# A change to a kernel

A Trainium2 kernel in raw Bass. Each change is traced through the code before it is run; then its result is given, and at the end why.

## The inputs

From the reference program:

~~~python
kernel_name = 'mk_conv_preact_d4_conv_nhwc768_r4_ed9d26'
~~~

The reference program's inputs, by name, type and shape:

~~~text
x: float32 [2, 48, 48, 192]
L0_conv_registers: float32 [16, 192]
L0_conv_qkv_w: float32 [576, 192]
L0_conv_qkv_b: float32 [576]
L0_conv_out_w: float32 [192, 192]
L0_conv_out_b: float32 [192]
L1_conv_in_proj_w: float32 [192, 192]
L1_conv_conv_w: float32 [96, 1, 3, 3]
L1_conv_conv_b: float32 [96]
L1_conv_x_proj_w: float32 [4, 44, 96]
L1_conv_dt_projs_w: float32 [4, 96, 12]
L1_conv_dt_projs_b: float32 [4, 96]
L1_conv_A_logs: float32 [384, 16]
L1_conv_Ds: float32 [384]
L1_conv_out_norm_g: float32 [96]
L1_conv_out_norm_b: float32 [96]
L1_conv_out_proj_w: float32 [192, 96]
L2_conv_in_proj_w: float32 [192, 192]
L2_conv_conv_w: float32 [96, 1, 3, 3]
L2_conv_conv_b: float32 [96]
L2_conv_x_proj_w: float32 [4, 44, 96]
L2_conv_dt_projs_w: float32 [4, 96, 12]
L2_conv_dt_projs_b: float32 [4, 96]
L2_conv_A_logs: float32 [384, 16]
L2_conv_Ds: float32 [384]
L2_conv_out_norm_g: float32 [96]
L2_conv_out_norm_b: float32 [96]
L2_conv_out_proj_w: float32 [192, 96]
L3_conv_qkv_w: float32 [192, 576]
L3_conv_qkv_b: float32 [576]
L3_conv_proj_w: float32 [192, 192]
L3_conv_proj_b: float32 [192]
L3_conv_rel_pos_h: float32 [31, 16]
L3_conv_rel_pos_w: float32 [31, 16]
~~~

## The kernel

This version passes the check below. Parts that the changes do not touch are left out, as marked.

~~~python
from contextlib import ExitStack
import numpy as np
import concourse.bass as bass
from concourse import mybir
F32 = mybir.dt.float32
F16 = mybir.dt.float16
BF16 = mybir.dt.bfloat16
ALU = mybir.AluOpType
ACT = mybir.ActivationFunctionType
AX_X = mybir.AxisListType.X
B, H, W, C = 2, 48, 48, 192
L = H * W
TOK = B * L
CP, CC = 96, 2
NH, HD = 12, 16
HPC = CP // HD
BH = B * NH
GROUPS = 32
GC = C // GROUPS
CH = 512
LCH = [(s, min(CH, L - s)) for s in range(0, L, CH)]
TCH = [(s, CH) for s in range(0, TOK, CH)]
NREG = 16
WIN = 7
PH, PW = 8, 16
NPH, NPW = H // PH, W // PW
NPT = NPH * NPW
KH, KW = PH + WIN - 1, PW + WIN - 1
CUTS = [(0, 5), (5, 5), (10, 4)]
# ... lines 30 to 35 left out
RK = 32
RW = NREL - 1
QROWS = 3 * HD + 2 * RW
KROWS = QROWS + 17
# ... lines 40 to 42 left out
    def __init__(self, eng, sem, base=0):
        self.eng, self.sem, self.base, self.n = eng, sem, base, 0
# ... lines 45 to 48 left out
class Scope:
# ... lines 50 to 58 left out
    def sb(self, name, shape, dtype=F32):
        return self.stack.enter_context(self.nc.sbuf_tensor(f"{self.name}_{name}", shape, dtype))
    def ps(self, name, shape, dtype=F32):
        return self.stack.enter_context(self.nc.psum_tensor(f"{self.name}_{name}", shape, dtype))
    def sem(self, name):
        self.sems.append(self.nc.alloc_semaphore(f"{self.name}_{name}"))
        return self.sems[-1]
    def block(self):
        return self.nc.Block()
def group_norm(nc, name, X, XN, group_mean, load=None):
    with Scope(nc, name) as s:
# ... lines 70 to 73 left out
        spread = s.sb("spread", [CP, CC * B])
# ... lines 75 to 79 left out
        loaded = s.sem("loaded")
        channel_ready, gm_ready, spread_ready, gv_ready = (
            s.sem(n) for n in ("channel", "gm", "spread", "gv"))
# ... lines 83 to 85 left out
        with s.block() as block:
            if load is not None:
                @block.sync
                def _(sp):
                    load(sp, loaded)
            @block.vector
            def _(dve):
# ... lines 93 to 108 left out
                dve.sem_inc(spread_ready, 1)
# ... lines 110 to 123 left out
            def _(pe):
                pe.wait_ge(channel_ready, 1)
                pe.matmul(gm_ps[:, 0:CC * B], group_mean[:, :], mv[:, :, 0], start=True, stop=True)\
                  .then_inc(gm_ready, 1)
                pe.wait_ge(spread_ready, 1)
                pe.matmul(gv_ps[:, 0:CC * B], group_mean[:, :], spread[:], start=True, stop=True)\
                  .then_inc(gv_ready, 1)
            @block.scalar
            def _(act):
                act.wait_ge(var_ready, 1)
                act.activation(sd[:], sd[:], ACT.Sqrt).then_inc(sd_ready, 1)
                act.wait_ge(affine_ready, 1)
                for n, (c, b) in enumerate(parts):
                    if n % 2 == 0:
                        act.activation(XN[:, c, b * L:(b + 1) * L], X[:, c, b * L:(b + 1) * L],
# ... lines 139 to 163 stand in the diff
                        mm = pe.matmul(acc[n % 4][:, 0:w], w_sb[:, k, m * CP:(m + 1) * CP],
                                       OT[:, k, at:at + w], start=k == 0, stop=k == chunks - 1)
                    mm.then_inc(ready, 1)
            @block.vector
            def _(dve):
                for n, (m, at, w) in enumerate(jobs):
                    dve.wait_ge(ready, n + 1)
                    x = X[:, m, at:at + w]
                    if bias_dram is not None:
                        dve.scalar_tensor_tensor(x, acc[n % 4][:, 0:w], b_sb[:, m:m + 1], x,
                                                 ALU.add, ALU.add).then_inc(added, 1)
                    else:
                        dve.tensor_tensor(x, acc[n % 4][:, 0:w], x, ALU.add).then_inc(added, 1)
                dve.wait_ge(added, len(jobs))
def qk_projection(nc, name, XN, wT, bias_dram, homes, regs=None, q_keep=None, early=(),
                  patches=False, copies=2):
    lch = [(at, PH * W) for at in range(0, L, PH * W)] if patches else LCH
    wide = L + (NREG if regs is not None else 0)
    with Scope(nc, name) as s:
# ... lines 183 to 189 left out
        loaded, ready, valued, rounded, split = (
            s.sem(n) for n in ("loaded", "ready", "valued", "rounded", "split"))
        stored = [s.sem(f"stored{i}") for i in range(2)]
        n_loads = 32 + (16 if regs is not None else 0)
        rows = [(q, c, b) for q in range(2) for c in range(CC) for b in range(B)]
        jobs = []
# ... lines 196 to 201 left out
        with s.block() as block:
            @block.sync
            def _(sp):
                sp.dma_start(w_sb[:], wT.rearrange("(k p) n -> p k n", p=CP)[:, :, 0:2 * C]).then_inc(loaded, 16)
                with nc.allow_non_contiguous_dma(reason="a bias column"):
                    sp.dma_start(b_sb[:], bias_dram[0:2 * C].rearrange("(c p) -> p c", p=CP))\
                      .then_inc(loaded, 16)
                if regs is not None:
                    sp.dma_start(r_sb[:], regs.rearrange("(k p) n -> p k n", p=CP)).then_inc(loaded, 16)
                for slot, (q, c, b) in enumerate(rows):
                    for load in early[slot::len(rows)]:
                        load(sp)
                    sp.wait_ge(split, per * (slot + 1))
                    for part, dst in homes(q, c, b):
                        sp.dma_start(dst, (hi, lo)[part][:, slot % 2, 0:wide]).then_inc(stored[slot % 2], 16)
                for x in stored:
                    sp.wait_ge(x, 16 * copies * len(rows) // 2)
            @block.tensor
            def _(pe):
                pe.wait_ge(loaded, n_loads)
                for n, (slot, q, c, b, at, w, is_reg) in enumerate(jobs):
                    if n >= 4:
                        pe.wait_ge(valued, n - 3)
                    for k in range(CC):
                        rhs = r_sb[:, k, :] if is_reg else XN[:, k, b * L + at:b * L + at + w]
                        mm = pe.matmul(acc[n % 4][:, 0:w], w_sb[:, k, q * C + c * CP:q * C + (c + 1) * CP],
                                       rhs, start=k == 0, stop=k == CC - 1)
                    mm.then_inc(ready, 1)
# ... lines 230 to 263 left out
            def _(act):
                for n, (slot, q, c, b, at, w, _) in enumerate(jobs):
                    act.wait_ge(valued, n + 1)
                    if slot >= 2:
                        act.wait_ge(stored[slot % 2], 16 * copies * (slot // 2))
                    act.activation(stored_order(n, hi[:, slot % 2, at:at + w]), home(n, value(n)), ACT.Copy)\
                       .then_inc(rounded, 1)
def v_projection(nc, name, XN, wT, bias_dram, V, regs=None):
    with Scope(nc, name) as s:
# ... lines 273 to 276 left out
        loaded, ready, done = s.sem("loaded"), s.sem("ready"), s.sem("done")
        n_loads = 32 + (16 if regs is not None else 0)
        jobs = [(n, 128) for n in range(TOK // 128)] + ([(TOK // 128, NREG)] if regs is not None else [])
        with s.block() as block:
            @block.sync
            def _(sp):
                sp.dma_start(w_sb[:], wT.rearrange("(k p) n -> p k n", p=CP)[:, :, 2 * C:3 * C]).then_inc(loaded, 16)
                sp.dma_start(bias[:], bias_dram[2 * C:3 * C].rearrange("(a n) -> a n", a=1).to_broadcast([128, C]))\
                  .then_inc(loaded, 16)
                if regs is not None:
                    sp.dma_start(r_sb[:], regs.rearrange("(k p) n -> p k n", p=CP)).then_inc(loaded, 16)
                sp.wait_ge(loaded, n_loads)
            @block.tensor
            def _(pe):
                pe.wait_ge(loaded, n_loads)
                for n, (tile, rows) in enumerate(jobs):
                    if n >= 4:
                        pe.wait_ge(done, n - 3)
                    for k in range(CC):
                        src = XN[:, k, tile * 128:(tile + 1) * 128] if rows == 128 else r_sb[:, k, :]
                        mm = pe.matmul(acc[n % 4][0:rows, 0:C], src, w_sb[:, k, :], start=k == 0, stop=k == CC - 1)
                    mm.then_inc(ready, 1)
            @block.vector
            def _(dve):
                dve.wait_ge(loaded, n_loads)
                for n, (tile, rows) in enumerate(jobs):
                    dve.wait_ge(ready, n + 1)
                    dve.tensor_tensor(V[0:rows, tile, :, 0:HD], acc[n % 4][0:rows, 0:C].rearrange("p (h d) -> p h d", d=HD),
                                      bias[0:rows, :].rearrange("p (h d) -> p h d", d=HD), ALU.add)\
                       .then_inc(done, 1)
                dve.wait_ge(done, len(jobs))
# ... lines 308 to 315 left out
def layer0_attention(nc, parts_dram, V, mask_d, eye_bf_d, eye, o_dram, sum_dram):
    HPB = 4
# ... lines 318 to 320 left out
    QP = NQ // 2
    WKR = WK + NREG
    PQ = PH * PW
    VO = HD + 1
    ROWS = [n * KW + (NREG if k == len(CUTS) - 1 else 0) for k, (_, n) in enumerate(CUTS)]
    LEAD = U
    JB = NH // HPB
    LOADS, STORES = 6 * 16, 8 * 16
    with Scope(nc, "l0a") as s:
# ... lines 330 to 335 left out
        P = s.sb("p", [PQ, 2, 2, WKR])
        PT = s.sb("pt", [128, 4, 2, len(CUTS), PQ])
        OS = [s.sb(f"os{i}", [128, QP, PQ]) for i in range(2)]
# ... lines 339 to 341 left out
        consts, ones_set, cleared = s.sem("consts"), s.sem("ones_set"), s.sem("cleared")
        loaded = [s.sem(f"loaded{i}") for i in range(HPB)]
        v_ready = [s.sem(f"v_ready{i}") for i in range(HPB)]
        stored = [s.sem(f"stored{i}") for i in range(2)]
# ... lines 346 to 348 left out
        def lead(eng, *sems):
            for x in sems:
                eng.sem_inc(x, LEAD)
# ... lines 352 to 357 left out
        with s.block() as block:
            @block.sync
            def _(sp):
                def load_pair(r, pair):
                    for e in (2 * pair, 2 * pair + 1):
                        row = r * (HPB * HD) + e * HD
# ... lines 364 to 389 left out
            def _(pool):
                for e in range(HPB):
                    pool.memset(VH[e][:, :, :, HD:VO], 1.0).then_inc(ones_set, 1)
                with pool.Fori(0, B) as b:
                    with pool.Fori(0, JB) as j:
                        i = pool.snap(b * JB + j)
                        for e in range(HPB):
                            pool.wait_ge(summed, i * NQ + (e // 2 + 1) * QP + LEAD - NQ)
                            for c, rows in enumerate(ROWS):
                                pool.wait_ge(ones_set, HPB)
                                pool.tensor_copy(VH[e][0:rows, :, c, 0:HD].unsqueeze(2),
                                                 V[0:rows, bass.ds(b * NPT, NPT), c, bass.ds(j * HPB + e, 1), :])\
                                    .then_inc(v_ready[e], 1)
# ... lines 403 to 501 left out
def ssm_conv(nc, name, XN, t, pre, U, UT, z_dram, eye):
# ... lines 503 to 505 left out
    with Scope(nc, name) as s:
# ... lines 507 to 517 left out
        loaded, padded, x_ready, placed, z_ready, z_moved, diag_made, taps_summed = (
            s.sem(n) for n in ("loaded", "padded", "x_ready", "placed", "z_ready", "z_moved", "diag_made",
                               "taps_summed"))
# ... lines 521 to 528 left out
        UNIT = 2 * PH
# ... lines 530 to 532 left out
        with s.block() as block:
            @block.sync
            def _(sp):
                sp.dma_start(w_sb[:], t[pre + "in_wT"].rearrange("(k p) n -> p k n", p=CP)).then_inc(loaded, 16)
                sp.dma_start(cw[:], t[pre + "conv_w"]).then_inc(loaded, 16)
                sp.dma_start(cb[:], t[pre + "conv_b"]).then_inc(loaded, 16)
                for n, (b, r) in enumerate(strips):
                    sp.wait_ge(z_moved, n + 1)
                    at = b * L + r * W
                    sp.dma_start(z_dram[:, at:at + STRIP], z[:, n % 2, :]).then_inc(z_stored[n % 2], 16)
                for x in z_stored:
                    sp.wait_ge(x, 16 * n_s // 2)
# ... lines 545 to 573 left out
            def _(pool):
                pool.memset(pad[:], 0.0).then_inc(padded, 1)
# ... lines 576 to 609 left out
            def _(dve):
# ... lines 611 to 615 left out
                for b, r in DVE_UNITS:
                    dve.wait_ge(placed, placed_for(b, r + UNIT))
                    c = image_of(conv[:, b, :])[:, r:r + UNIT, :]
                    for k in range(9):
                        src = pad[:, b, r + k // 3:r + k // 3 + UNIT, k % 3:k % 3 + W]
# ... lines 621 to 632 left out
def ssm_prepare(nc, name, t, pre, U, UT, dt_dram, du_dram, bc_dram, skip_dram):
    LEAD = 4
    with Scope(nc, name) as s:
# ... lines 636 to 648 left out
        loaded = s.sem("loaded")
# ... lines 650 to 657 left out
        stored = {k: s.sem(f"stored_{k}") for k in ("x0", "x1", *parts)}
        skipped, skip_stored, skip_own = s.sem("skipped"), s.sem("skip_stored"), s.sem("skip_own")
        STORES = {"x0": 2 * 16, "x1": 2 * 16, "t": 16, "u": 16}
        ROUNDS = {"x0": B * ND // 2, "x1": B * ND // 2, "t": B * ND, "u": B * ND}
        def lead(eng, *sems):
            for x in sems:
                eng.sem_inc(x, LEAD)
# ... lines 665 to 851 left out
        EYE = s.sb("eye", [DI, DI])
# ... lines 853 to 868 left out
        loaded = [s.sem(f"loaded{i}") for i in range(2)]
# ... lines 870 to 1065 left out
def ssm_gate(nc, name, t, pre, eye, ones_mean, y_dram, skip_dram, z_dram, YG):
# ... lines 1067 to 1069 left out
    with Scope(nc, name) as s:
# ... lines 1071 to 1082 left out
        loaded = [s.sem(f"loaded{b}") for b in range(B)]
# ... lines 1084 to 1089 left out
        jobs = [(b, r * W) for b in range(B) for r in range(0, H, PH)]
# ... lines 1091 to 1097 left out
            def _(sp):
                sp.dma_start(g[:], t[pre + "norm_g"]).then_inc(consts, 16)
                sp.dma_start(bb[:], t[pre + "norm_b"]).then_inc(consts, 16)
                for b in range(B):
                    sp.dma_start(z[:, b, :], z_dram[:, b * L:(b + 1) * L]).then_inc(z_loaded[b], 16)
                for b in range(B):
                    for dst, src in ((y, y_dram[2 * b + 1]), (yt, y_dram[2 * b + 2]), (sk, skip_dram[b])):
                        sp.dma_start(dst[:, b, :], src).then_inc(loaded[b], 16)
# ... lines 1106 to 1182 left out
def rel_terms(nc, name, QF, t, qx_dram, hx_dram):
    RG = 5
    LEAD = 16
    with Scope(nc, name) as s:
# ... lines 1187 to 1191 left out
        loaded, relative, cleared, ready, rounded, split = (
            s.sem(n) for n in ("loaded", "relative", "cleared", "ready", "rounded", "split"))
        stored = [s.sem(f"stored{i}") for i in range(2)]
        rows = [(grp, kind) for grp in range(2) for kind in range(2)]
        NR = len(rows)
        STORES = 16 * 2 * B
        NGR = RW // RG
        jobs = [(r, g) for r in range(NR) for g in range(NGR)]
        J = len(jobs)
        def lead(eng, *sems):
            for x in sems:
                eng.sem_inc(x, LEAD)
# ... lines 1204 to 1214 left out
        with s.block() as block:
            @block.sync
            def _(sp):
                sp.dma_start(table[:], t["l3_rel"][0]).then_inc(loaded, 16)
                sp.dma_start(last[:], t["l3_rel"][1]).then_inc(loaded, 16)
                for c in range(CC):
                    for r, (grp, kind) in enumerate(rows):
                        sp.wait_ge(split, c * J + (r + 1) * NGR + LEAD)
                        for b in range(B):
                            head = c * HPC + b * NH + 3 * grp
                            for part, buf in enumerate((hi, lo)):
                                if kind == 0:
                                    dst = hx_dram[head:head + 3, :, part, :]
                                    src = buf[0][:, b, :]
                                else:
                                    at = 3 * HD + part * RW
                                    dst = qx_dram[head:head + 3, at:at + RW, :]
                                    src = buf[1][3 * (RK - RW):3 * RK, b, :]
                                sp.dma_start(dst.rearrange("e k l -> k e l"), src).then_inc(stored[kind], 16)
                for x in stored:
                    sp.wait_ge(x, STORES * NR // 2 * CC + 1)
            @block.gpsimd
            def _(pool):
                for x in (hi, lo):
                    for b in range(B):
                        pool.memset(image(x[0], b)[:, RW:H, :], 0.0).then_inc(cleared, 1)
                        pool.memset(image(x[1], b)[:, :, RW:W], 0.0).then_inc(cleared, 1)
            @block.tensor
            def _(pe):
                pe.wait_ge(relative, 1)
                lead(pe, ready)
                for c in range(CC):
                    for n, (r, g) in enumerate(jobs):
                        grp, kind = rows[r]
                        q = QF[:, c, :].rearrange("p (b h w) -> p b h w", b=B, w=W)
                        pe.wait_ge(split, c * J + n - 3 + LEAD)
                        for x in range(RG):
                            at = g * RG + x
                            rhs = q[:, :, at, :] if kind == 0 else q[:, :, :, at]
                            lhs = table[:, kind, grp, RW - 1 - at:RW - 1 - at + RK, :].rearrange("p k e -> p (k e)")
                            mm = pe.matmul(acc[n % 4][:, x * B * H:(x + 1) * B * H], lhs, rhs, start=True, stop=True)
                        mm.then_inc(ready, 1)
            @block.scalar
            def _(act):
                lead(act, rounded)
                for x in stored:
                    act.sem_inc(x, 1)
                act.wait_ge(cleared, 4 * B)
                for c in range(CC):
                    for n, (r, g) in enumerate(jobs):
                        kind = rows[r][1]
                        act.wait_ge(ready, c * J + n + 1 + LEAD)
                        if g == 0:
                            act.wait_ge(stored[kind], c * (STORES * NR // 2) + r // 2 * STORES + 1)
                        act.activation(home(n, hi), banked(n), ACT.Copy).then_inc(rounded, 1)
            @block.vector
            def _(dve):
                lead(dve, split)
                dve.wait_ge(loaded, 32)
                dve.tensor_tensor(table[:], table[:], last[:], ALU.subtract).then_inc(relative, 1)
                dve.wait_ge(cleared, 4 * B)
                for c in range(CC):
# ... lines 1277 to 1283 stand in the diff
    KT = L // 128
    NQC = len(LCH)
    PAIRS = KT // 2
    SPH = NQC * PAIRS
    ST = HPB * SPH
    RG = 8 * W
    NRG = L // RG
# ... lines 1291 to 1302 stand in the diff
        VH = [s.sb(f"vh{i}", [128, KT, ONE]) for i in range(HPB)]
        P = s.sb("p", [128, NP, 2, CH])
        MX = s.sb("mx", [128, HPB, KT, NRG])
        M = s.sb("m", [128, KT])
# ... lines 1307 to 1312 stand in the diff
        o_ps = s.ps("o", [128, CH])
        consts, cleared = s.sem("consts"), s.sem("cleared")
# ... lines 1315 to 1321 stand in the diff
        units = []
        for e in range(HPB):
            for x in range(SPH):
                if x == FOLD_AT:
                    units.append(("fold", e - 1))
                units.append(("score", e * SPH + x))
        NU = len(units)
        unit_of = {u: n for n, u in enumerate(units)}
# ... lines 1330 to 1334 left out
        for e in range(HPB):
            for q, (qc, a, n) in enumerate(QUADS):
                last = e * SPH + qc * PAIRS + a + n - 1
# ... lines 1338 to 1353 left out
        def before_loop():
            for h in range(2):
                for slot in range(SPH if h == 0 else AHEAD):
                    for place in range(3):
                        for pos, what in mx_at.get((slot, place), []):
                            if (h, what[0]) != (0, "turn"):
                                yield h * NX + pos + (1 if h == 0 and pos < TURN_AT else 0), h, pos, what
        def variant(g):
            return max(g - (NRG - VAR), 0)
        def lead(eng, *sems):
            for x in sems:
                eng.sem_inc(x, START.get(x, LEAD))
        def load_head(sp, head, buf):
            sp.dma_start(K[buf][0:3 * HD, :], kx_dram[bass.ds(head, 1), :, :].rearrange("a r l -> (a r) l"))\
              .then_inc(loaded[buf], 16)
            for v in range(VAR):
                sp.dma_start(Q[buf][0:QROWS, v, :], qx_dram[bass.ds(head, 1), :, :].rearrange("a r l -> (a r) l"))\
                  .then_inc(loaded[buf], 16)
                sp.dma_start(Q[buf][QROWS:QROWS + 16, v, :],
                             hx_dram[bass.ds(head, 1), v * 8:(v + 1) * 8, :, :].rearrange("a r p l -> (a r p) l"))\
                  .then_inc(loaded[buf], 16)
        def load_shift(sp, buf):
# ... lines 1376 to 1388 stand in the diff
                for i in range(HPB):
                    sp.dma_start(K[i][3 * HD:KROWS, :], t["l3_places"]).then_inc(consts, 16)
                sp.dma_start(SEL[:], t["l3_sel"]).then_inc(consts, 16)
                for h in range(2):
                    load_head(sp, h, h)
                sp.wait_ge(mx_taken, NX + TURN_AT + 1 + LEAD)
                load_shift(sp, 0)
                with sp.Fori(0, NI) as i:
                    for e in range(HPB):
# ... lines 1398 to 1408 stand in the diff
                    sp.wait_ge(shift_loaded[b], SHIFTS * (NI + (1 if b < 1 else 0)))
            @block.gpsimd
            def _(pool):
                for i in range(HPB):
# ... lines 1413 to 1434 stand in the diff
                    out = mx_ps[bank]
                    if what[0] == "turn":
                        pe.transpose(out[0:KT, 0:128], M[:], eye[:, :]).then_inc(mx_made, 1)
                    else:
                        qt, g = divmod(what[1], NRG)
                        rows = KROWS - 1
                        pe.matmul(out[:, 0:RG], Q[h % HPB][0:rows, variant(g), qt * 128:(qt + 1) * 128],
                                  K[h % HPB][0:rows, g * RG:(g + 1) * RG], start=True, stop=True)\
                          .then_inc(mx_made, 1)
                def maxima(i, g, place):
                    for h, pos, what in stream(g, place):
                        if pos == 0:
                            pe.wait_ge(loaded[h % HPB], i * LOADS + (h // HPB + 1) * LOADS)
                        if what[0] == "turn":
                            pe.wait_ge(m_made, i * HPB + (h + LEAD))
                        mx_pass(i * (HPB * NX) + (h * NX + pos), h, (h + pos) % NR, what)
                def score(i, g, y):
                    e, x = divmod(g, SPH)
                    at, w = LCH[x // PAIRS]
                    n = unit_of["score", g]
                    if y == 0:
                        if x == 0:
                            pe.wait_ge(shift_loaded[e], i * SHIFTS + SHIFTS)
# ... lines 1458 to 1463 left out
                def values(i, e, q):
# ... lines 1465 to 1470 left out
                    if a == 0:
                        pe.wait_ge(o_taken, i * (HPB * NQC) + (e * NQC + qc + LEAD))
# ... lines 1473 to 1479 left out
                def fold(i, e, n):
                    pe.wait_ge(exped, i * NU + (n - 1 + LEAD))
                    pe.wait_ge(o_taken, i * (HPB * NQC) + ((e + 1) * NQC + LEAD))
# ... lines 1483 to 1489 left out
                pe.wait_ge(loaded[0], LOADS)
                pe.wait_ge(loaded[1], LOADS)
                for number, h, pos, what in before_loop():
                    if what[0] == "turn":
                        pe.wait_ge(m_made, h + LEAD)
# ... lines 1495 to 1512 left out
            def _(act):
                lead(act, exped, o_taken, out_stored)
                def take_o(i, e, qc):
                    at, w = LCH[qc]
                    act.wait_ge(summed, i * (HPB * NQD) + (e * NQD + (qc + 1) * (NQD // NQC) + LEAD))
                    act.activation(OS[:, at:at + w], o_ps[:, 0:w], ACT.Copy).then_inc(o_taken, 1)
                def take_out(i, e, n):
                    at, w = LCH[-1]
                    act.wait_ge(scored, i * NU + (n + 1 + LEAD))
                    act.wait_ge(out_stored, i * (HPB * STORES) + ((e + 1) * STORES + LEAD))
                    act.activation(OUT[:, 0, :], s_ps[n % 2][:, 0, :], ACT.Copy)
                    act.activation(OUT[0:32, 1, 0:w], s_ps[n % 2][0:32, 1, 0:w], ACT.Copy).then_inc(exped, 1)
                with act.Fori(0, NI) as i:
                    for g in range(ST):
                        e, x = divmod(g, SPH)
                        w = LCH[x // PAIRS][1]
                        if x == FOLD_AT:
# ... lines 1530 to 1532 left out
                        before = quad_of[g - NP] + 1 if g >= NP else quad_of[g - NP + ST] + 1 - HPB * NQD
                        act.wait_ge(summed, i * (HPB * NQD) + (before + LEAD))
                        act.activation(P[:, g % NP, :, 0:w], s_ps[n % 2][:, :, 0:w], ACT.Exp).then_inc(exped, 1)
                        for f, qc in ends_at.get(g, []):
                            take_o(i, f, qc)
                for g in range(2):
                    for f, qc in ends_at.get(g, []):
                        take_o(NI, f, qc)
# ... lines 1541 to 1547 stand in the diff
                        dve.tensor_scalar(M16[:], mx_ps[bank][0:KT, 0:128], -1.0, None, ALU.mult).then_inc(mx_taken, 1)
                    else:
                        qt, g = divmod(what[1], NRG)
                        dve.tensor_reduce(MX[:, h % HPB, qt, g:g + 1], mx_ps[bank][:, 0:RG], AX_X, ALU.max)\
                           .then_inc(mx_taken, 1)
                def join(number, h):
                    dve.wait_ge(mx_taken, number + LEAD)
                    dve.tensor_reduce(M[:], MX[:, h % HPB, :, :], AX_X, ALU.max).then_inc(m_made, 1)
                for number, h, pos, what in before_loop():
                    if h == 1 and pos == JOIN_AT:
                        join(NX, 0)
                    mx_take(number, h, number % NR, what)
                with dve.Fori(0, NI) as i:
                    for g in range(ST):
                        for place in range(3):
                            for h, pos, what in stream(g, place):
                                if pos == JOIN_AT:
                                    join(i * (HPB * NX) + h * NX, h - 1)
# ... lines 1566 to 1571 stand in the diff
        INV = s.sb("inv", [128, BH * L // 128])
        SPREAD = s.sb("spread", [CP, CC, TOK])
        RAW = s.sb("raw", [CP, CC, TOK]) if patches else OT
        sums_loaded, inverted, inv_stored, divided = (s.sem(n) for n in (
            "sums_loaded", "inverted", "inv_stored", "divided"))
        rows = [(c, b) for c in range(CC) for b in range(B)]
        loaded = [s.sem(f"loaded{i}") for i in range(len(rows))]
        spread = [s.sem(f"spread{i}") for i in range(len(rows))]
        flat = lambda d: d[:, :].rearrange("a l -> (a l)").rearrange("(p n) -> p n", p=128)
        with s.block() as block:
            @block.sync
            def _(sp):
                sp.dma_start(SUMS[:], flat(sum_dram)).then_inc(sums_loaded, 16)
                for r, (c, b) in enumerate(rows):
                    for part, src in o_rows(c, b):
                        sp.dma_start(RAW[part, c, b * L:(b + 1) * L], src).then_inc(loaded[r], 16)
                sp.wait_ge(inverted, 1)
                sp.dma_start(flat(inv_dram), INV[:]).then_inc(inv_stored, 16)
                sp.wait_ge(inv_stored, 16)
                for r, (c, b) in enumerate(rows):
                    for h in range(HPC):
                        head = b * NH + c * HPC + h
                        sp.dma_start(SPREAD[h * HD:(h + 1) * HD, c, b * L:(b + 1) * L],
                                     inv_dram[head:head + 1, :].to_broadcast([HD, L])).then_inc(spread[r], 16)
            @block.vector
            def _(dve):
                dve.wait_ge(sums_loaded, 16)
                dve.reciprocal(INV[:], SUMS[:]).then_inc(inverted, 1)
                for r, (c, b) in enumerate(rows):
                    dve.wait_ge(loaded[r], 16 * len(o_rows(c, b)))
                    dve.wait_ge(spread[r], 16 * HPC)
                    strips = NPH if patches else 1
                    for g in range(strips):
                        tokens = slice(b * L + g * (L // strips), b * L + (g + 1) * (L // strips))
                        home, raw, inv = OT[:, c, tokens], RAW[:, c, tokens], SPREAD[:, c, tokens]
                        if patches:
                            home = home.rearrange("p (h x w) -> p x h w", x=NPW, w=PW)
                            raw, inv = (m.rearrange("p (x h w) -> p x h w", x=NPW, w=PW) for m in (raw, inv))
                        dve.tensor_tensor(home, raw, inv, ALU.mult).then_inc(divided, 1)
                dve.wait_ge(divided, len(rows) * (NPH if patches else 1))
def build(nc, t, out):
    with ExitStack() as outer:
        g = Scope(nc, "g")
        outer.enter_context(g)
        X = g.sb("x", [CP, CC, TOK])
        group_mean = g.sb("group_mean", [CP, CP])
        eye = g.sb("eye", [128, 128])
        ones_mean = g.sb("ones_mean", [DI, DI])
        def dram(name, shape, dtype):
            return nc.dram_tensor(name, shape, dtype, kind="Internal").ap()
        def load(sp, sem):
# ... lines 1623 to 1627 left out
            sp.dma_start(eye[:], t["eye"]).then_inc(sem, 16)
            sp.dma_start(ones_mean[:], t["ones_mean"]).then_inc(sem, 16)
        load.total = 16 * (CC * B + 3)
        with Scope(nc, "l0") as s0:
            parts = [[dram(f"l0_{w}{p}", [B * C, LK], F16) for p in range(2)] for w in "qk"]
            v_dram = dram("l0_values", [TOK + 128, C], F32)
            o_dram = dram("l0_out", [B * C, L], F32)
            sum_dram = dram("l0_sums", [BH, L], F32)
            inv_dram = dram("l0_inverses", [BH, L], F32)
            V = s0.sb("v", [110, B * NPT, len(CUTS), NH, HD])
            v_stored, v_loaded = s0.sem("v_stored"), s0.sem("v_loaded")
            def patch_loads():
                def transfer(dst, src):
                    return lambda sp: sp.dma_start(dst.rearrange("p h e -> p (h e)"), src).then_inc(v_loaded, 16)
                loads = []
                reg_at = CUTS[-1][1] * KW
                for b in range(B):
                    for p in range(NPT):
                        _, (kr, kc), _ = window_of(p)
                        for c, (r0, nr) in enumerate(CUTS):
                            src = v_dram[b * L:(b + 1) * L, :].rearrange("(h w) e -> h w e", w=W)
# ... lines 1649 to 1653 left out
            with Scope(nc, "l0n") as sn:
                XN = sn.sb("xn", [CP, CC, TOK])
# ... lines 1656 to 1661 left out
                        def _(sp):
                            half = TOK // 256
                            for k in range(2):
                                sp.dma_start(
                                    v_dram[0:TOK, :].rearrange("(n p) e -> p n e", p=128)[:, k * half:(k + 1) * half, :],
                                    VT[:, k * half:(k + 1) * half, :, :].rearrange("p n h e -> p n (h e)"))\
                                  .then_inc(v_stored, 16)
                            sp.dma_start(v_dram[TOK:TOK + NREG, :],
                                         VT[0:NREG, TOK // 128, :, :].rearrange("p h e -> p (h e)")).then_inc(v_stored, 16)
                            sp.wait_ge(v_stored, 48)
# ... lines 1672 to 1678 left out
                def _(sp):
                    sp.wait_ge(v_loaded, 16 * B * NPT * (len(CUTS) + 1))
            layer0_attention(nc, parts, V, t["l0_mask"], t["eye_bf"], eye, o_dram, sum_dram)
        with Scope(nc, "l0o") as so:
            OT = so.sb("ot", [CP, CC, TOK])
            load_output(nc, "l0t", lambda c, b: [(slice(0, CP), o_dram[b * C + c * CP:b * C + (c + 1) * CP, :])],
                        sum_dram, inv_dram, OT, patches=True)
            out_projection(nc, "l0p", X, OT, t["l0_owT"], t["L0_conv_out_b"], CP, CC)
        for layer in (1, 2):
# ... lines 1688 to 1691 left out
            du_dram = dram(pre + "dup", [B * ND, 3, DI, L], BF16)
            bc_dram = dram(pre + "bcp", [B * ND * 2, NS, L], F32)
            y_dram = dram(pre + "y", [B * 2 + 1, DI, L], F32)
            with Scope(nc, pre + "u") as su:
                U = su.sb("u", [DI, B, L])
                UT = su.sb("ut", [DI, B, L])
                with Scope(nc, pre + "n") as sn:
                    XN = sn.sb("xn", [CP, CC, TOK])
                    group_norm(nc, f"gn{layer}", X, XN, group_mean)
                    ssm_conv(nc, pre + "conv", XN, t, pre, U, UT, z_dram, eye)
                ssm_prepare(nc, pre + "prep", t, pre, U, UT, dt_dram, du_dram, bc_dram, skip_dram)
            ssm_scan(nc, pre + "scan", t, pre, dt_dram, du_dram, bc_dram, y_dram)
            with Scope(nc, pre + "o") as so:
                YG = so.sb("yg", [DI, 1, TOK])
                ssm_gate(nc, pre + "gate", t, pre, eye, ones_mean, y_dram, skip_dram, z_dram, YG)
                out_projection(nc, pre + "proj", X, YG, t[pre + "owT"], None, DI, 1)
        qx_dram = dram("l3_qx", [BH, QROWS, L], F16)
        kx_dram = dram("l3_kx", [BH, 3 * HD, L], F16)
# ... lines 1710 to 1716 stand in the diff
            return [(part, x[heads, j * HD:(j + 1) * HD, :]) for j, part in enumerate(order)]
        with Scope(nc, "l3") as s3:
            V = s3.sb("v", [128, TOK // 128, NH, HD])
            with Scope(nc, "l3q") as sq:
                QF = sq.sb("qf", [CP, CC, TOK])
                with Scope(nc, "l3n") as sn:
                    XN = sn.sb("xn", [CP, CC, TOK])
                    group_norm(nc, "gn3", X, XN, group_mean)
# ... lines 1725 to 1745 stand in the diff
    p = np.arange(CP)
    k["group_mean"] = (p[:, None] // GC == p[None, :] // GC).astype(np.float32) / GC
    k["ones_mean"] = np.full((DI, DI), 1.0 / DI, np.float32)
    ch = np.arange(DI)[:, None, None] % 32
    k["pick"] = (ch == 8 * np.arange(4)[None, :, None] + np.arange(128)[None, None] // NS).astype(bf16)
    col = np.arange(32)[None, None]
    k["state_sum"] = (col == 8 * np.arange(4)[None, :, None] + np.arange(128)[:, None, None] // NS).astype(np.float32)
    places = np.zeros((KROWS - 3 * HD, L), np.float16)
    key, row, col = np.arange(L), np.arange(L) // W, np.arange(L) % W
    for part in range(2):
        on = col >= FAR
        places[part * RW + col[on] - FAR, key[on]] = 1
        on = row >= H - RK
        places[2 * RW + 2 * (row[on] % 8) + part, key[on]] = 1
# ... lines 1760 to 1796 left out
        for head in range(HPC):
# ... lines 1798 to 1827 left out
~~~

## The check

Each version is built for the chip and then run in the instruction-level simulator with its race detector on. The run must end, and the outputs must be finite and agree with the reference within bounds. A version can fail by a data race, a semaphore race, a deadlock, NaN or inf, wrong values, a read of memory that it has not written, or a refusal by the build. The simulator fills memory that was never written with NaN and refuses most reads of bytes that still belong to an earlier tile.

## Change 1, to the kernel above

~~~diff
--- before.py
+++ after.py
@@ -139,25 +139,37 @@
                                        ACT.Identity, scale=rstd[:, n:n + 1], bias=shift[:, n:n + 1])\
                            .then_inc(xn_act, 1)
                 act.wait_ge(xn_act, 2)
-def out_projection(nc, name, X, OT, wT, bias_dram, rows, chunks):
+def out_projection(nc, name, X, OT, wT, bias_dram, rows, chunks, o_rows=None, out=None):
     with Scope(nc, name) as s:
         w_sb = s.sb("w", [rows, chunks, C])
         b_sb = s.sb("b", [CP, CC])
         acc = [s.ps(f"acc{i}", [CP, CH]) for i in range(4)]
-        loaded, ready, added = s.sem("loaded"), s.sem("ready"), s.sem("added")
-        jobs = [(m, at, w) for m in range(CC) for at, w in TCH]
+        loaded, ready, added, stored = (s.sem(n) for n in ("loaded", "ready", "added", "stored"))
+        o_loaded = [s.sem(f"o_loaded{b}") for b in range(B)]
+        jobs = [(m, at, w) for at, w in TCH for m in range(CC)]
         with s.block() as block:
             @block.sync
             def _(sp):
+                if o_rows is not None:
+                    for b in range(B):
+                        for c in range(chunks):
+                            sp.dma_start(OT[:, c, b * L:(b + 1) * L], o_rows(c, b)).then_inc(o_loaded[b], 16)
                 sp.dma_start(w_sb[:], wT.rearrange("(k p) n -> p k n", p=rows)).then_inc(loaded, 16)
                 if bias_dram is not None:
                     with nc.allow_non_contiguous_dma(reason="a bias column"):
                         sp.dma_start(b_sb[:], bias_dram.rearrange("(c p) -> p c", p=CP)).then_inc(loaded, 16)
                 sp.wait_ge(loaded, 32 if bias_dram is not None else 16)
+                if out is not None:
+                    for n, (m, at, w) in enumerate(jobs):
+                        sp.wait_ge(added, n + 1)
+                        sp.dma_start(out[m * CP:(m + 1) * CP, at:at + w], X[:, m, at:at + w]).then_inc(stored, 16)
+                    sp.wait_ge(stored, 16 * len(jobs))
             @block.tensor
             def _(pe):
                 pe.wait_ge(loaded, 32 if bias_dram is not None else 16)
                 for n, (m, at, w) in enumerate(jobs):
+                    if o_rows is not None:
+                        pe.wait_ge(o_loaded[(at + w - 1) // L], 16 * chunks)
                     if n >= 4:
                         pe.wait_ge(added, n - 3)
                     for k in range(chunks):
@@ -1277,7 +1289,7 @@
                     for n, (r, g) in enumerate(jobs):
                         dve.wait_ge(rounded, c * J + n + 1 + LEAD)
                         dve.tensor_tensor(home(n, lo), banked(n), home(n, hi), ALU.subtract).then_inc(split, 1)
-def layer3_attention(nc, t, qx_dram, kx_dram, hx_dram, V, eye, o_dram, sum_dram):
+def layer3_attention(nc, t, qx_dram, kx_dram, hx_dram, V, eye, o_dram, sum_dram, inv_dram):
     LEAD = 160
     HPB = 3
     NI = BH // HPB
@@ -1291,12 +1303,12 @@
     VAR = RK // 8
     NMX = KT * NRG
     NR = 3
-    AHEAD, FOLD_AT, JOIN_AT, TURN_AT = 8, 6, 2, 6
+    AHEAD, FOLD_AT, JOIN_AT, TURN_AT, INVERT_AT = 8, 6, 2, 6, 20
     QUADS = [(qc, a, min(2, PAIRS - a)) for qc in range(NQC) for a in range(0, PAIRS, 2)]
     NQD = len(QUADS)
     ONE = 2 * HD
     NP = 5
-    LOADS, SHIFTS, STORES = 16 * (2 * VAR + 1), 16 * VAR, 16 * 2 * NQC
+    LOADS, SHIFTS, STORES = 16 * (2 * VAR + 1), 16 * VAR, 16 * NQC
     with Scope(nc, "l3a") as s:
         Q = [s.sb(f"q{i}", [KROWS, VAR, L], F16) for i in range(HPB)]
         K = [s.sb(f"k{i}", [KROWS, L], F16) for i in range(HPB)]
@@ -1307,6 +1319,10 @@
         M16 = s.sb("m16", [KT, 128], F16)
         OS = s.sb("os", [128, L])
         OUT = s.sb("out", [128, 2, CH])
+        SUMS = s.sb("sums", [128, KT])
+        INV = s.sb("inv", [128, KT])
+        SPREAD = s.sb("spread", [128, 2, CH])
+        NORM = s.sb("norm", [128, 2, CH])
         SEL = s.sb("sel", [128, 32])
         s_ps = [s.ps(f"s{i}", [128, 2, CH]) for i in range(2)]
         mx_ps = [s.ps(f"mx{i}", [128, CH]) for i in range(NR)]
@@ -1315,7 +1331,9 @@
         loaded = [s.sem(f"loaded{i}") for i in range(HPB)]
         v_ready = [s.sem(f"v_ready{i}") for i in range(HPB)]
         shift_loaded = [s.sem(f"shift_loaded{i}") for i in range(HPB)]
-        out_stored = s.sem("out_stored")
+        sums_stored, sums_loaded, inverted, inv_stored, inv_spread, divided, out_stored = (
+            s.sem(n) for n in ("sums_stored", "sums_loaded", "inverted", "inv_stored", "inv_spread", "divided",
+                               "out_stored"))
         scored, exped, summed, o_taken, mx_made, mx_taken, m_made = (
             s.sem(n) for n in ("scored", "exped", "summed", "o_taken", "mx_made", "mx_taken", "m_made"))
         START = {summed: LEAD - 2, o_taken: LEAD - 1, mx_made: LEAD + 1, mx_taken: LEAD + 1}
@@ -1376,13 +1394,27 @@
             for v in range(VAR):
                 sp.dma_start(Q[buf][KROWS - 1:KROWS, v, :].rearrange("a (t q) -> a t q", q=128), M16[:, :])\
                   .then_inc(shift_loaded[buf], 16)
-        def store_out(sp, row):
+        def pieces(tile):
             for j in range(NQC):
                 at, w = LCH[j]
-                src = OUT[32 * (j % 4):32 * (j % 4) + 32, j // 4, 0:w]
+                yield at, w, tile[32 * (j % 4):32 * (j % 4) + 32, j // 4, 0:w]
+        def store_out(sp, row, count):
+            for at, w, src in pieces(OUT):
+                sp.dma_start(sum_dram[bass.ds(row, 1), at:at + w], src[HD:HD + 1, :]).then_inc(sums_stored, 16)
+            sp.wait_ge(sums_stored, count * STORES + LEAD)
+            sp.dma_start(SUMS[:], sum_dram[bass.ds(row, 1), :].rearrange("a (p n) -> (a p) n", p=128))\
+              .then_inc(sums_loaded, 16)
+            sp.wait_ge(inverted, count + LEAD)
+            sp.dma_start(inv_dram[bass.ds(row, 1), :].rearrange("a (p n) -> (a p) n", p=128), INV[:])\
+              .then_inc(inv_stored, 16)
+            sp.wait_ge(inv_stored, count * 16 + LEAD)
+            for at, w, dst in pieces(SPREAD):
+                sp.dma_start(dst[0:HD, :], inv_dram[bass.ds(row, 1), at:at + w].to_broadcast([HD, w]))\
+                  .then_inc(inv_spread, 16)
+            sp.wait_ge(divided, count + LEAD)
+            for at, w, src in pieces(NORM):
                 sp.dma_start(o_dram[bass.ds(row, 1), :, at:at + w].rearrange("a d l -> (a d) l"), src[0:HD, :])\
                   .then_inc(out_stored, 16)
-                sp.dma_start(sum_dram[bass.ds(row, 1), at:at + w], src[HD:HD + 1, :]).then_inc(out_stored, 16)
         with s.block() as block:
             @block.sync
             def _(sp):
@@ -1398,11 +1430,11 @@
                         sp.wait_ge(scored, i * NU + (score_unit(e * SPH - 1) + 1 + LEAD))
                         load_head(sp, (i * HPB + e + 2) % BH, (e + 2) % HPB)
                         sp.wait_ge(exped, i * NU + (unit_of["fold", e - 1] + 1 + LEAD))
-                        store_out(sp, i * HPB + e)
+                        store_out(sp, i * HPB + e, i * HPB + (e + 1))
                         sp.wait_ge(mx_taken, i * (HPB * NX) + ((e + 2) * NX + TURN_AT + 1 + LEAD))
                         load_shift(sp, (e + 1) % HPB)
                 sp.wait_ge(exped, NI * NU + 1 + LEAD)
-                store_out(sp, BH)
+                store_out(sp, BH, BH + 1)
                 sp.wait_ge(out_stored, STORES * (BH + 1) + LEAD)
                 for b in range(HPB):
                     sp.wait_ge(loaded[b], LOADS * (NI + (1 if b < 2 else 0)))
@@ -1413,22 +1445,31 @@
                     pool.memset(VH[i][:], 0.0).then_inc(cleared, 1)
                 pool.memset(P[:], 0.0).then_inc(cleared, 1)
                 pool.memset(OS[:], 0.0).then_inc(cleared, 1)
-                pool.wait_ge(cleared, HPB + 2)
+                pool.memset(SPREAD[:], 0.0).then_inc(cleared, 1)
+                pool.wait_ge(cleared, HPB + 3)
                 for i in range(HPB):
                     pool.memset(VH[i][:, :, HD:ONE], 1.0).then_inc(cleared, 1)
+                for x in (sums_stored, sums_loaded, inv_stored, inv_spread, divided):
+                    pool.sem_inc(x, LEAD)
+                def divide(count):
+                    pool.wait_ge(inv_spread, count * STORES + LEAD)
+                    pool.wait_ge(out_stored, count * STORES - STORES + LEAD)
+                    pool.tensor_tensor(NORM[:], OUT[:], SPREAD[:], ALU.mult).then_inc(divided, 1)
                 with pool.Fori(0, B) as b:
                     with pool.Fori(0, NH // HPB) as j:
                         i = pool.snap(b * (NH // HPB) + j)
                         for e in range(HPB):
-                            pool.wait_ge(cleared, 2 * HPB + 2)
+                            pool.wait_ge(cleared, 2 * HPB + 3)
                             pool.wait_ge(summed, i * (HPB * NQD) + ((e + 1 - HPB) * NQD + LEAD))
                             pool.tensor_copy(VH[e][:, :, 0:HD].unsqueeze(2),
                                              V[:, bass.ds(b * KT, KT), bass.ds(j * HPB + e, 1), :])\
                                 .then_inc(v_ready[e], 1)
+                            divide(i * HPB + (e + 1))
+                divide(BH + 1)
             @block.tensor
             def _(pe):
                 pe.wait_ge(consts, 16 * (HPB + 1))
-                pe.wait_ge(cleared, 2 * HPB + 2)
+                pe.wait_ge(cleared, 2 * HPB + 3)
                 lead(pe, scored, summed, mx_made)
                 def mx_pass(number, h, bank, what):
                     pe.wait_ge(mx_taken, number + (LEAD + 1 - NR))
@@ -1541,7 +1582,11 @@
                 take_out(NI, -1, 0)
             @block.vector
             def _(dve):
-                lead(dve, m_made, mx_taken)
+                lead(dve, m_made, mx_taken, inverted)
+                def invert(count):
+                    dve.wait_ge(sums_loaded, count * 16 + LEAD)
+                    dve.wait_ge(inv_stored, count * 16 - 16 + LEAD)
+                    dve.reciprocal(INV[:], SUMS[:]).then_inc(inverted, 1)
                 def mx_take(number, h, bank, what):
                     dve.wait_ge(mx_made, number + (LEAD + 1))
                     if what[0] == "turn":
@@ -1566,6 +1611,9 @@
                                 if what[0] == "turn":
                                     dve.wait_ge(shift_loaded[(h - 2) % HPB], i * SHIFTS + ((h - 2) // HPB + 1) * SHIFTS)
                                 mx_take(i * (HPB * NX) + (h * NX + pos), h, (h + pos) % NR, what)
+                        if g % SPH == INVERT_AT:
+                            invert(i * HPB + (g // SPH + 1))
+                invert(BH + 1)
 def load_output(nc, name, o_rows, sum_dram, inv_dram, OT, patches=False):
     with Scope(nc, name) as s:
         SUMS = s.sb("sums", [128, BH * L // 128])
@@ -1710,7 +1758,7 @@
         hx_dram = dram("l3_hx", [BH, RK, 2, L], F16)
         ox_dram = dram("l3_out", [BH + 1, HD, L], F32)
         sum_dram = dram("l3_sums", [BH + 1, L], F32)
-        inv_dram = dram("l3_inverses", [BH, L], F32)
+        inv_dram = dram("l3_inverses", [BH + 1, L], F32)
         def l3_homes(q, c, b):
             heads = slice(b * NH + c * HPC, b * NH + (c + 1) * HPC)
             x, order = ((qx_dram, (0, 0, 1)), (kx_dram, (0, 1, 0)))[q]
@@ -1725,21 +1773,13 @@
                     v_projection(nc, "l3v", XN, t["l3_wT"], t["l3_b"], V)
                     qk_projection(nc, "l3qk", XN, t["l3_wT"], t["l3_b"], l3_homes, q_keep=QF, copies=3)
                 rel_terms(nc, "l3r", QF, t, qx_dram, hx_dram)
-            layer3_attention(nc, t, qx_dram, kx_dram, hx_dram, V, eye, ox_dram, sum_dram)
+            layer3_attention(nc, t, qx_dram, kx_dram, hx_dram, V, eye, ox_dram, sum_dram, inv_dram)
         with Scope(nc, "l3o") as so:
             OT = so.sb("ot", [CP, CC, TOK])
             def l3_rows(c, b):
                 head = b * NH + c * HPC + 1
-                return [(slice(0, CP), ox_dram[head:head + HPC, :, :].rearrange("h d l -> (h d) l"))]
-            load_output(nc, "l3l", l3_rows, sum_dram[1:BH + 1, :], inv_dram, OT)
-            out_projection(nc, "l3p", X, OT, t["l3_pwT"], t["l3_pb"], CP, CC)
-        stored = g.sem("stored")
-        with nc.Block() as block:
-            @block.sync
-            def _(sp):
-                for c in range(CC):
-                    sp.dma_start(out[c * CP:(c + 1) * CP, :], X[:, c, :]).then_inc(stored, 16)
-                sp.wait_ge(stored, 16 * CC)
+                return ox_dram[head:head + HPC, :, :].rearrange("h d l -> (h d) l")
+            out_projection(nc, "l3p", X, OT, t["l3_pwT"], t["l3_pb"], CP, CC, l3_rows, out)
 def shape_constants():
     bf16 = mybir.dt.np(BF16)
     k = {}
~~~

### Trace

1. The diff in order.
- `out_projection`: jobs reordered, `o_loaded[b]` loads of OT, per-job store to `out` on `stored`.
- Constants: `INVERT_AT` = 20, `STORES` = 16 * NQC = 80.
- New SBUF: SUMS, INV, SPREAD, NORM.
- New semaphores: sums_stored, sums_loaded, inverted, inv_stored, inv_spread, divided.
- `store_out`: sums to DRAM, reload, inverse to DRAM, broadcast load, product, output store.
- Pool: SPREAD memset, `cleared` counts, leads, `divide`.
- DVE: `invert` at slot 20 of each head and once at the end.
- Tail: `inv_dram` has BH+1 rows; `load_output` and the final store block go from layer 3.

2. `out_projection`, OT. L = 2304. Job chunk 0 ends at 511 and waits o_loaded[0] >= 16 * 2. Chunk 4 covers 2048 to 2559, so (2559)//2304 = 1 and it waits only o_loaded[1]. Can batch 0 be missing there? Jobs 0 to 7 on the same PE queue already waited o_loaded[0] >= 32, so it closes. The last chunk ends at 4607, index 1.

3. `out_projection`, X. There are 9 * 2 = 18 jobs. The store of job n waits `added` >= n + 1, and DVE writes each (m, at) slice once. PE waits `added` >= n - 3 before reusing acc[n % 4]. `stored` is waited only in total, 288, and that wait replaces the removed block's final wait. Layers 1 and 2 pass neither new argument, and only their job order changes. `l3_rows` gives 6 heads * 16 = 96 rows of ox_dram, matching CP.

4. Space in layer 3: X and constants near 38,100 bytes, V 27,648, Q 55,296, K 13,824, VH 6,912, P 20,480, MX/M/M16 about 1,620, OS 9,216, OUT 4,096, and the new tiles 8,336, plus SEL. That is near 186,000 bytes against about 212,992 usable.

5. Semaphore values, first trip, count = 1. `sums_stored` needs 80 + 160 = 240, that is, all five DMAs and the Pool lead. `sums_loaded` needs 176, `inverted` 161, `inv_stored` 176, `inv_spread` 240, `divided` 161. Middle, i = 4, e = 1: count = 14, sums_stored 1280. Last: count = 25, sums_stored 2160. Can a later DMA fill an earlier wait? SP issues each next batch only after `divided`, which follows the earlier full counts, so no.

6. Buffer reuse. SUMS is reloaded after `inverted` of the last round. INV is rewritten after `inv_stored >= count * 16 - 16 + LEAD`. SPREAD is reloaded after `divided`. NORM is rewritten after `out_stored >= count * STORES - STORES + LEAD`. OUT is rewritten by `take_out` after out_stored (e + 1) * STORES, whose stores follow both `sums_stored` and `divided`. The SPREAD memset precedes the DMA writes: Pool waits `cleared` >= 6 and only then adds the leads that SP needs. The final `cleared` total is 6 + 3 = 9 = 2 * HPB + 3. These hold.

7. Deadlock. SP stays in `store_out` for head e until DVE reaches slot 20 and Pool divides. PE needs shift_loaded[e] at slot 0 of head e, loaded by SP in the preceding trip (or before the loop). Head e + 2 is loaded before `store_out`. VH[e + 1] is copied after divide(e), around slot 20 of head e, and is needed only in head e + 1. ACT's `take_out` is at slot 6, ahead of slot 20. SP's earlier mx_taken wait is met in the preceding head. No cycle shows; `invert(BH + 1)` and `divide(BH + 1)` match count 25.

8. Operand of `divide`: `pool.tensor_tensor(NORM[:], OUT[:], SPREAD[:], ALU.mult)` is SBUF only, which the Trainium skill's GPSIMD page requires since that engine has no PSUM access. Who writes all of OUT? `take_out` writes `OUT[:, 0, :]` and `OUT[0:32, 1, 0:w]`, w = 2304 - 2048 = 256. OUT[32:128, 1, :] and OUT[0:32, 1, 256:512] have no writer: Pool's memsets cover VH, P, OS and SPREAD, and the printed ACT and DVE code writes no other part of OUT. The old code read only the written pieces by DMA. The product therefore reads unwritten bytes on its first trip. Those lanes of NORM are never stored, yet the read itself occurs.

9. What does the first reciprocal read? Round count = 1 stores row 0, the pipeline's placeholder for "fold -1". The Pool sets OS to 0.0. `take_o` for head -1 covers the quads finishing at g = 0 and 1, built from P slots which the memset also left at 0.0 (the last pairs of head -1 sit in slots 2 to 4, while exps of g = 0 and 1 write slots 0 and 1). The ones in `VH[i][:, :, HD:ONE]` times a zero P give 0. So OS, including its sum rows, is zero when `take_out(0, -1, ...)` reads the folded result, and OUT's piece row HD is zero.

10. Following it: `sum_dram[0]` is zeros and SUMS is [128, 18] of zeros. `dve.reciprocal(INV[:], SUMS[:])` with count 1 then gives inf everywhere. INV goes to inv_dram row 0, the broadcast puts inf in SPREAD, and 0 * inf is NaN in NORM's stored rows, written to ox_dram row 0. Does a line keep this out? The old `load_output` took `sum_dram[1:BH + 1, :]` and so skipped row 0 before its reciprocal; the new `invert` runs for every count from 1, row 0 included. `l3_rows` starts at head 1, so the final output does not consume it, but non-finite values arise on the way.

11. Order of the two. Reciprocal for count 1 precedes the inv_stored and inv_spread waits, hence precedes `divide(1)`. The inf is therefore met before the unwritten OUT read. Both are certain on every schedule. Semaphores, deadlock and space hold. The forecast is a stop for a non-finite value at the first reciprocal, with the unwritten part of OUT as the runner-up.

Verdict before the run: it produces NaN or inf (chance of passing: 12 in 100).

### Result

The version produced NaN or inf.

~~~text
NonfiniteError: l3a_inv has 2304 nonfinite elements, 100%
~~~

## Trying a fix

Steps 9 and 10 found it: `l3a_inv` is `INV`, and 2304 is its 128 * 18 elements, all from zero sums of row 0. Seeding `OS` and `P` with ones makes those sums positive. Step 8's unwritten part of `OUT` is cleared too.

~~~diff
--- before.py
+++ after.py
@@ -1444,8 +1444,9 @@
                 for i in range(HPB):
                     pool.memset(VH[i][:], 0.0).then_inc(cleared, 1)
-                pool.memset(P[:], 0.0).then_inc(cleared, 1)
-                pool.memset(OS[:], 0.0).then_inc(cleared, 1)
+                pool.memset(P[:], 1.0).then_inc(cleared, 1)
+                pool.memset(OS[:], 1.0).then_inc(cleared, 1)
                 pool.memset(SPREAD[:], 0.0).then_inc(cleared, 1)
-                pool.wait_ge(cleared, HPB + 3)
+                pool.memset(OUT[:], 0.0).then_inc(cleared, 1)
+                pool.wait_ge(cleared, HPB + 4)
                 for i in range(HPB):
                     pool.memset(VH[i][:, :, HD:ONE], 1.0).then_inc(cleared, 1)
@@ -1460,5 +1461,5 @@
                         i = pool.snap(b * (NH // HPB) + j)
                         for e in range(HPB):
-                            pool.wait_ge(cleared, 2 * HPB + 3)
+                            pool.wait_ge(cleared, 2 * HPB + 4)
                             pool.wait_ge(summed, i * (HPB * NQD) + ((e + 1 - HPB) * NQD + LEAD))
                             pool.tensor_copy(VH[e][:, :, 0:HD].unsqueeze(2),
@@ -1470,5 +1471,5 @@
             def _(pe):
                 pe.wait_ge(consts, 16 * (HPB + 1))
-                pe.wait_ge(cleared, 2 * HPB + 3)
+                pe.wait_ge(cleared, 2 * HPB + 4)
                 lead(pe, scored, summed, mx_made)
                 def mx_pass(number, h, bank, what):
~~~

Chunks 0 to 3 fold ones from `OS`; the last chunk likely multiplies ones in `VH` by positive `P`, so every placeholder sum is positive. `cleared` now totals 10, and PE's wait orders the `OUT` memset before `take_out` through `scored`. No space is added. Left-out fold and value lines, or a fault hidden behind the reciprocal, remain the risk. Chance of passing: 84 in 100.

The patched version passed the check.

The run confirms that the seeds of ones and the `OUT` memset together let the kernel end with finite values; neither was run alone, so the `OUT` memset is not proven necessary. The patched version was not run on a chip. It cures the fault: row 0 now has a finite inverse. The reordering and pipelined division stay. The cost is one more memset, for which the tensor engine also waits. The pass shows that no sum of row 0 is zero in the simulator; that the ones in `P` and `OS` make the sums positive rests on left-out lines of `values` and `fold` and on the unprinted contents of `l3_sel`.

## Why change 1 failed

A reciprocal is finite only where its input is nonzero, and a software pipeline's placeholder round is bound by that as well. What row 0 holds comes from the code; that a nonfinite value ends the run comes from the message. Before change 1, `load_output` was given `sum_dram[1:BH + 1, :]`, so row 0 was never inverted. By the code, a chip's final output would not have used the bad row: `INV` and the used parts of `SPREAD` are rewritten in the next round, and `l3_rows` starts at head 1.

The trace in hindsight. The forecast of the trace was right, and steps 9 and 10 decided it. Step 9 leans on left-out lines: those that fill `ends_at` and most of `values`, for which quads of the placeholder are summed, and most of `fold`, for how `OS` reaches `OUT`; the message agrees with all sums being zero.

The failing run stopped before step 8's read of the unwritten parts of `OUT`. The patched version clears `OUT` first, so that read meets zeros. Whether it alone would have stopped the kernel is not run.

To carry over. When a division moves from after a software pipeline into it, check what the pipeline's placeholder round divides by; a zero fill that was harmless to copy need not be harmless to invert.
